# A change to a kernel

A Trainium2 kernel in Tile. Each change is traced through the code before it is run; then its result is given, and at the end why.

## The inputs

From the reference program:

~~~python
kernel_name = 'mk_hybrid_d1_jaxref_r8_64bb93'
~~~

The reference program's inputs, by name, type and shape:

~~~text
L0_attn_a_x: float32 [8, 512, 128]
L0_attn_a_Wq: float32 [128, 128]
L0_attn_a_Wk: float32 [128, 128]
L0_attn_a_Wv: float32 [128, 128]
L0_attn_a_Wb: float32 [16, 128]
L0_attn_a_Wo: float32 [128, 128]
L0_attn_a_conv_q: float32 [128, 4]
L0_attn_a_conv_k: float32 [128, 4]
L0_attn_a_conv_v: float32 [128, 4]
L0_attn_a_o_norm_w: float32 [8]
L0_attn_b_Wq: float32 [128, 128]
L0_attn_b_Wk: float32 [128, 128]
L0_attn_b_Wv: float32 [128, 128]
L0_attn_b_Wo: float32 [128, 128]
L0_attn_b_bo: float32 [128]
L0_ffn_Wg: float32 [128, 8]
L0_ffn_W1: float32 [8, 128, 256]
L0_ffn_W2: float32 [8, 256, 128]
~~~

## The kernel

This version passes the check below.

~~~python
from contextlib import ExitStack
import concourse.bass as bass
import concourse.tile as tile
from concourse import mybir
from concourse.masks import make_identity
from concourse._compat import with_exitstack
F32 = mybir.dt.float32
AF = mybir.ActivationFunctionType
ALU = mybir.AluOpType
AX = mybir.AxisListType
PSUM = bass.MemoryType.PSUM
DRAM = bass.MemoryType.DRAM
P = 128
NH = 16
HD = 8
NB = 8
CH = 128
HB = 4
NE = 8
NF = 256
V1 = HD + 1
SUB = 8
STAGGER = 6
LN_EPS = 1e-5
ATT_A_EPS = 1e-6
ATT_B_EPS = 1e-5
@with_exitstack
def kernel_body(
    ctx: ExitStack,
    tc: tile.TileContext,
    x: bass.AP,
    a_wT: bass.AP,
    a_woT: bass.AP,
    a_conv: bass.AP,
    a_onorm: bass.AP,
    b_wT: bass.AP,
    b_woT: bass.AP,
    b_bo: bass.AP,
    f_wg: bass.AP,
    f_w1: bass.AP,
    f_w2: bass.AP,
    out: bass.AP,
):
    nc = tc.nc
    B, T, D = x.shape
    NCH = T // CH
    const = ctx.enter_context(tc.tile_pool(name="const", bufs=1))
    dram = ctx.enter_context(tc.tile_pool(name="dram", bufs=2, space=DRAM))
    xp = ctx.enter_context(tc.tile_pool(name="xp", bufs=4))
    work = ctx.enter_context(tc.tile_pool(name="work", bufs=2))
    small = ctx.enter_context(tc.tile_pool(name="small", bufs=4))
    conv = ctx.enter_context(tc.tile_pool(name="conv", bufs=2))
    pair = ctx.enter_context(tc.tile_pool(name="pair", bufs=1))
    rec = ctx.enter_context(tc.tile_pool(name="rec", bufs=2))
    ffn = ctx.enter_context(tc.tile_pool(name="ffn", bufs=3))
    lin = ctx.enter_context(tc.tile_pool(name="lin", bufs=2))
    ps_tr = ctx.enter_context(tc.tile_pool(name="ps_tr", bufs=2, space=PSUM))
    ps_mm = ctx.enter_context(tc.tile_pool(name="ps_mm", bufs=2, space=PSUM))
    ps_h = ctx.enter_context(tc.tile_pool(name="ps_h", bufs=2, space=PSUM))
    ps_y = ctx.enter_context(tc.tile_pool(name="ps_y", bufs=2, space=PSUM))
    def psum_mm(name):
        return ps_mm.tile([P, 512], F32, tag="mm", name=name)
    wa = const.tile([P, 3 * D + NH], F32, name="wa")
    nc.sync.dma_start(wa, a_wT)
    cw = const.tile([P, 3, 4], F32, name="cw")
    nc.scalar.dma_start(cw, a_conv)
    woa = const.tile([P, D], F32, name="woa")
    nc.scalar.dma_start(woa, a_woT)
    onw = const.tile([P, 1], F32, name="onw")
    nc.scalar.dma_start(onw, a_onorm)
    wg = const.tile([P, NE], F32, name="wg")
    nc.scalar.dma_start(wg, f_wg)
    w1 = const.tile([P, NE, NF], F32, name="w1")
    w2 = const.tile([P, 2 * NE, D], F32, name="w2")
    wb = const.tile([P, 3 * D], F32, name="wb")
    wob = const.tile([P, D], F32, name="wob")
    bob = const.tile([P, D], F32, name="bob")
    def load_later_weights():
        nc.scalar.dma_start(w1, f_w1.rearrange("e d f -> d e f"))
        nc.scalar.dma_start(w2, f_w2.rearrange("e (c p) d -> p (e c) d", p=P))
        nc.scalar.dma_start(wb, b_wT)
        nc.scalar.dma_start(wob, b_woT)
        nc.scalar.dma_start(bob, b_bo.to_broadcast([P, D]))
    ident = const.tile([P, P], F32, name="ident")
    make_identity(nc, ident)
    woan = const.tile([P, D], F32, name="woan")
    nc.vector.tensor_scalar(woan, woa, onw, None, ALU.mult)
    tri = const.tile([P, P], F32, name="tri")
    nc.gpsimd.memset(tri, 1.0)
    nc.gpsimd.affine_select(
        out=tri, in_=tri, compare_op=ALU.is_ge, fill=0.0, base=0, pattern=[[1, P]], channel_multiplier=-1
    )
    hmask = const.tile([P, NH, V1], F32, name="hmask")
    nc.gpsimd.memset(hmask, 1.0)
    nc.gpsimd.affine_select(
        out=hmask, in_=hmask, compare_op=ALU.is_ge, fill=0.0, base=0,
        pattern=[[-HD, NH], [0, V1]], channel_multiplier=1,
    )
    nc.gpsimd.affine_select(
        out=hmask, in_=hmask, compare_op=ALU.is_ge, fill=0.0, base=HD - 1,
        pattern=[[HD, NH], [0, V1]], channel_multiplier=-1,
    )
    rank = const.tile([P, HB, NE], F32, name="rank")
    for e in range(NE):
        nc.vector.memset(rank[:, :, e : e + 1], float(NE - e))
    mhalf = const.tile([P, HB], F32, name="mhalf")
    nc.vector.memset(mhalf, -0.5)
    tail = const.tile([P, 3, NB, 3], F32, name="tail")
    nc.vector.memset(tail, 0.0)
    sbd = const.tile([P, NB, NH * V1], F32, name="sbd")
    xts = {}
    def layer_norm(xt, name):
        st = small.tile([P, HB, 6], F32, tag="st", name=f"st_{name}")
        mv = small.tile([P, HB, 2], F32, tag="mv", name=f"mv_{name}")
        for j in range(HB):
            nc.vector.bn_stats(st[:, j, :], xt[:, j, :])
            nc.vector.bn_aggr(mv[:, j, :], st[:, j, :])
        rs = small.tile([P, HB], F32, tag="rs", name=f"rs_{name}")
        nc.vector.tensor_scalar(rs, mv[:, :, 1], LN_EPS, None, ALU.add)
        nc.gpsimd.tensor_tensor(rs, rs, mhalf, ALU.pow)
        xn = work.tile([P, HB, D], F32, tag="xn", name=f"xn_{name}")
        for j in range(HB):
            nc.gpsimd.tensor_scalar(
                xn[:, j, :], xt[:, j, :], mv[:, j, 0:1], rs[:, j : j + 1], ALU.subtract, ALU.mult
            )
        return xn
    def transposed(src, pool, tag, name):
        pt = ps_tr.tile([P, HB * P], F32, tag="tr", name=f"pt_{name}")
        for j in range(HB):
            nc.tensor.transpose(pt[:, j * P : (j + 1) * P], src[:, j, :], ident)
        dst = pool.tile([P, HB * P], F32, tag=tag, name=f"{tag}_{name}")
        nc.scalar.copy(dst, pt)
        return dst
    def delta_rule(c, carry):
        scr = dram.tile([3, NB, NH * HD, CH], F32, tag="scr", name=f"scr_{c}")
        scb = dram.tile([NB, NH, CH], F32, tag="scb", name=f"scb_{c}")
        for hf in range(2):
            n = f"a{c}_{hf}"
            b0 = hf * HB
            xt = xp.tile([P, HB, D], F32, tag="x", name=f"x_{n}")
            xts[c, hf] = xt
            nc.sync.dma_start(
                xt, x[b0 : b0 + HB, c * CH : (c + 1) * CH, :].rearrange("b t d -> t b d")
            )
            yield
            xn = layer_norm(xt, n)
            yield
            xnT = transposed(xn, work, "xnT", n)
            yield
            for s in range(3):
                pp = psum_mm(f"pp_{n}_{s}")
                nc.tensor.matmul(pp, wa[:, s * D : (s + 1) * D], xnT, start=True, stop=True)
                raw = conv.tile([P, HB, CH + 3], F32, tag="raw", name=f"raw_{n}_{s}")
                tl = tail[:, s, b0 : b0 + HB, :]
                nc.vector.tensor_copy(raw[:, :, 0:3], tl)
                nc.scalar.copy(raw[:, :, 3 : CH + 3], pp.rearrange("p (b t) -> p b t", b=HB))
                if c + 1 < NCH:
                    nc.vector.tensor_copy(tl, raw[:, :, CH : CH + 3])
                y = conv.tile([P, HB, CH], F32, tag="y", name=f"y_{n}_{s}")
                nc.vector.tensor_scalar(y, raw[:, :, 0:CH], cw[:, s, 0:1], None, ALU.mult)
                for k in range(1, 4):
                    nc.vector.scalar_tensor_tensor(
                        y, raw[:, :, k : k + CH], cw[:, s, k : k + 1], y, ALU.mult, ALU.add
                    )
                ya = conv.tile([P, HB, CH], F32, tag="ya", name=f"ya_{n}_{s}")
                nc.scalar.activation(ya, y, AF.Silu)
                nc.sync.dma_start(scr[s, b0 : b0 + HB].rearrange("b c t -> c b t"), ya)
                yield
            pb = psum_mm(f"pb_{n}")
            nc.tensor.matmul(pb[:NH, :], wa[:, 3 * D :], xnT, start=True, stop=True)
            bt = conv.tile([NH, HB, CH], F32, tag="bt", name=f"bt_{n}")
            nc.scalar.activation(bt, pb[:NH, :].rearrange("p (b t) -> p b t", b=HB), AF.Sigmoid)
            nc.sync.dma_start(scb[b0 : b0 + HB].rearrange("b h t -> h b t"), bt)
            yield
        qk = pair.tile([P, 2, HD, CH], F32, tag="qk", name=f"qk_{c}")
        vv = pair.tile([P, HD, CH], F32, tag="vo", name=f"vv_{c}")
        be = pair.tile([P, CH], F32, tag="be", name=f"be_{c}")
        for s, dst in ((0, qk[:, 0]), (1, qk[:, 1]), (2, vv)):
            nc.sync.dma_start(dst, scr[s].rearrange("b (h d) t -> (b h) d t", d=HD))
        nc.sync.dma_start(be, scb.rearrange("b h t -> (b h) t"))
        yield
        sq = pair.tile([P, 2, CH, HD], F32, tag="t8", name=f"sq_{c}")
        for s in range(2):
            nc.gpsimd.tensor_tensor(sq[:, s].rearrange("p t d -> p d t"), qk[:, s], qk[:, s], ALU.mult)
        nrm = pair.tile([P, 2, CH], F32, tag="nrm", name=f"nrm_{c}")
        nc.vector.tensor_reduce(nrm, sq, AX.X, ALU.add)
        nc.vector.tensor_scalar(nrm[:, 0], nrm[:, 0], ATT_A_EPS * ATT_A_EPS, float(HD), ALU.max, ALU.mult)
        nc.vector.tensor_scalar(nrm[:, 1], nrm[:, 1], ATT_A_EPS * ATT_A_EPS, None, ALU.max)
        nc.scalar.activation(nrm, nrm, AF.Sqrt)
        nc.vector.reciprocal(nrm, nrm)
        qkn = pair.tile([P, 2, CH, HD], F32, tag="qkn", name=f"qkn_{c}")
        for s in (1, 0):
            nc.vector.tensor_tensor(
                qkn[:, s].rearrange("p t d -> p d t"), qk[:, s],
                nrm[:, s].unsqueeze(1).to_broadcast([P, HD, CH]), ALU.mult,
            )
        qn, kn = qkn[:, 0], qkn[:, 1]
        yield
        nbe = pair.tile([P, CH], F32, tag="nbe", name=f"nbe_{c}")
        nc.vector.tensor_scalar(nbe, be, -1.0, None, ALU.mult)
        W = pair.tile([P, CH, 2 * HD], F32, tag="t8", name=f"W_{c}")
        nc.vector.tensor_tensor(
            W[:, :, 0:HD], kn, nbe.unsqueeze(2).to_broadcast([P, CH, HD]), ALU.mult
        )
        nc.vector.tensor_tensor(
            W[:, :, HD:].rearrange("p t m -> p m t"), vv,
            be.unsqueeze(1).to_broadcast([P, HD, CH]), ALU.mult,
        )
        Wp = W.rearrange("p (s i) d -> p s i d", i=2)
        knp = kn.rearrange("p (s i) d -> p s i d", i=2)
        qnp = qn.rearrange("p (s i) d -> p s i d", i=2)
        NS = CH // 2
        pr = pair.tile([P, NS, HD], F32, tag="pr", name=f"pr_{c}")
        nc.vector.tensor_tensor(pr, Wp[:, :, 1, 0:HD], knp[:, :, 0, :], ALU.mult)
        kk = pair.tile([P, NS], F32, tag="kk", name=f"kk_{c}")
        nc.vector.tensor_reduce(kk, pr, AX.X, ALU.add)
        w01 = pair.tile([P, NS, 2 * HD], F32, tag="t4", name=f"w01_{c}")
        nc.vector.tensor_tensor(
            w01, Wp[:, :, 0, :], kk.unsqueeze(2).to_broadcast([P, NS, 2 * HD]), ALU.mult
        )
        nc.vector.tensor_tensor(Wp[:, :, 1, :], Wp[:, :, 1, :], w01, ALU.add)
        pq = pair.tile([P, NS, HD], F32, tag="pr", name=f"pq_{c}")
        nc.gpsimd.tensor_tensor(pq, qnp[:, :, 0, :], knp[:, :, 0, :], ALU.mult)
        qk0 = pair.tile([P, NS], F32, tag="qk0", name=f"qk0_{c}")
        nc.vector.tensor_reduce(qk0, pq, AX.X, ALU.add)
        yield
        vn = pair.tile([P, NS, 2, HD], F32, tag="vn", name=f"vn_{c}")
        o = pair.tile([P, CH, HD], F32, tag="vo", name=f"o_{c}")
        op = o.rearrange("p (s i) m -> p s i m", i=2)
        for g in range(NS // SUB):
            s0 = g * SUB
            st = rec.tile([P, SUB + 1, 3, HD, HD], F32, tag="st", name=f"st_{c}_{g}")
            pj = rec.tile([P, SUB, 2, HD, V1], F32, tag="pj", name=f"pj_{c}_{g}")
            nc.gpsimd.tensor_copy(pj[:, :, :, :, HD], Wp[:, s0 : s0 + SUB, :, HD:])
            if carry[0] is None:
                nc.vector.memset(st[:, 0, 2], 0.0)
            else:
                nc.vector.tensor_copy(st[:, 0, 2], carry[0])
            for s in range(SUB):
                S = st[:, s, 2]
                nc.vector.tensor_tensor(
                    pj[:, s, :, :, 0:HD],
                    S.unsqueeze(1).to_broadcast([P, 2, HD, HD]),
                    Wp[:, s0 + s, :, 0:HD].unsqueeze(2).to_broadcast([P, 2, HD, HD]),
                    ALU.mult,
                )
                nc.vector.tensor_reduce(vn[:, s0 + s], pj[:, s], AX.X, ALU.add)
                nc.vector.tensor_tensor(
                    st[:, s, 0:2],
                    vn[:, s0 + s].unsqueeze(3).to_broadcast([P, 2, HD, HD]),
                    knp[:, s0 + s].unsqueeze(2).to_broadcast([P, 2, HD, HD]),
                    ALU.mult,
                )
                nc.vector.tensor_reduce(
                    st[:, s + 1, 2], st[:, s].rearrange("p i m d -> p m d i"), AX.X, ALU.add
                )
                yield
            carry[0] = st[:, SUB, 2]
            for i in range(2):
                po = rec.tile([P, SUB, HD, HD], F32, tag="po", name=f"po_{c}_{g}_{i}")
                nc.gpsimd.tensor_tensor(
                    po, st[:, i : i + SUB, 2],
                    qnp[:, s0 : s0 + SUB, i, :].unsqueeze(2).to_broadcast([P, SUB, HD, HD]),
                    ALU.mult,
                )
                nc.vector.tensor_reduce(op[:, s0 : s0 + SUB, i, :], po, AX.X, ALU.add)
            yield
        oc = pair.tile([P, NS, HD], F32, tag="pr", name=f"oc_{c}")
        nc.vector.tensor_tensor(
            oc, vn[:, :, 0, :], qk0.unsqueeze(2).to_broadcast([P, NS, HD]), ALU.mult
        )
        nc.vector.tensor_tensor(op[:, :, 0, :], op[:, :, 0, :], oc, ALU.add)
        so = pair.tile([P, CH, HD], F32, tag="t4", name=f"so_{c}")
        nc.gpsimd.tensor_tensor(so, o, o, ALU.mult)
        rms = pair.tile([P, CH], F32, tag="rms", name=f"rms_{c}")
        nc.vector.tensor_reduce(rms, so, AX.X, ALU.add)
        nc.vector.tensor_scalar(rms, rms, 1.0 / HD, ATT_A_EPS, ALU.mult, ALU.add)
        nc.scalar.activation(rms, rms, AF.Sqrt)
        nc.vector.reciprocal(rms, rms)
        on = pair.tile([P, HD, CH], F32, tag="t4", name=f"on_{c}")
        nc.vector.tensor_tensor(
            on.rearrange("p m t -> p t m"), o, rms.unsqueeze(2).to_broadcast([P, CH, HD]), ALU.mult
        )
        sco = dram.tile([NB, NH * HD, CH], F32, tag="sco", name=f"sco_{c}")
        nc.sync.dma_start(sco.rearrange("b (h m) t -> (b h) m t", m=HD), on)
        oTs[c] = []
        for hf in range(2):
            oT = work.tile([P, HB, CH], F32, tag="oT", name=f"oT_{c}_{hf}", bufs=4)
            nc.sync.dma_start(oT, sco[hf * HB : (hf + 1) * HB].rearrange("b c t -> c b t"))
            oTs[c].append(oT)
        yield
    oTs = {}
    def add_projected(xt, lhsT, w, name):
        po = psum_mm(f"po_{name}")
        for j in range(HB):
            nc.tensor.matmul(po[:, j * D : (j + 1) * D], lhsT[:, j], w, start=True, stop=True)
        nc.vector.tensor_tensor(xt, xt, po.rearrange("p (b d) -> p b d", b=HB), ALU.add)
    def routed(xn, name):
        xnT = transposed(xn, work, "xnT", name)
        pl = psum_mm(f"pl_{name}")
        for j in range(HB):
            nc.tensor.matmul(
                pl[:, j * NE : (j + 1) * NE], xnT[:, j * P : (j + 1) * P], wg, start=True, stop=True
            )
        shape = [P, HB, NE]
        def tl(tag):
            return small.tile(shape, F32, tag=tag, name=f"{tag}_{name}", bufs=2)
        def row(tag):
            return small.tile([P, HB], F32, tag=tag, name=f"{tag}_{name}", bufs=2)
        def over_experts(r):
            return r.unsqueeze(2).to_broadcast(shape)
        lg = tl("lg")
        nc.vector.tensor_copy(lg, pl[:, 0 : HB * NE].rearrange("p (b e) -> p b e", b=HB))
        mx = row("mx")
        nc.vector.tensor_reduce(mx, lg, AX.X, ALU.max)
        nc.vector.tensor_tensor(lg, lg, over_experts(mx), ALU.subtract)
        p1 = tl("p1")
        nc.scalar.activation(p1, lg, AF.Exp)
        z = row("z")
        nc.vector.tensor_reduce(z, p1, AX.X, ALU.add)
        nc.vector.reciprocal(z, z)
        nc.vector.tensor_tensor(p1, p1, over_experts(z), ALU.mult)
        def first_of_largest(p, k):
            m = row(f"m{k}")
            nc.vector.tensor_reduce(m, p, AX.X, ALU.max)
            hot = tl(f"hot{k}")
            nc.vector.tensor_tensor(hot, p, over_experts(m), ALU.is_ge)
            nc.vector.tensor_tensor(hot, hot, rank, ALU.mult)
            r = row(f"r{k}")
            nc.vector.tensor_reduce(r, hot, AX.X, ALU.max)
            nc.vector.tensor_tensor(hot, hot, over_experts(r), ALU.is_equal)
            return m, hot
        m1, hot1 = first_of_largest(p1, 1)
        p2 = tl("p2")
        nc.vector.scalar_tensor_tensor(p2, hot1, -2.0, p1, ALU.mult, ALU.add)
        m2, hot2 = first_of_largest(p2, 2)
        ws = row("ws")
        nc.vector.tensor_tensor(ws, m1, m2, ALU.add)
        nc.vector.reciprocal(ws, ws)
        cb = tl("cb")
        nc.vector.tensor_tensor(hot1, hot1, over_experts(m1), ALU.mult)
        nc.vector.tensor_tensor(hot2, hot2, over_experts(m2), ALU.mult)
        nc.vector.tensor_tensor(hot1, hot1, hot2, ALU.add)
        nc.vector.tensor_tensor(cb, hot1, over_experts(ws), ALU.mult)
        return cb
    def moe(xt, name):
        xn = layer_norm(xt, name)
        yield
        cb = routed(xn, name)
        yield
        py = ps_y.tile([P, HB * P], F32, tag="y", name=f"py_{name}")
        behind = []
        def second():
            i, hT = behind.pop(0)
            nc.tensor.matmul(py, w2[:, i, :], hT, start=(i == 0), stop=(i == 2 * NE - 1))
        def scaled(e):
            xs = ffn.tile([P, HB, D], F32, tag="xs", name=f"xs_{name}_{e}")
            nc.gpsimd.tensor_tensor(
                xs, xn, cb[:, :, e : e + 1].to_broadcast([P, HB, D]), ALU.mult
            )
            return transposed(xs, ffn, "xsT", f"{name}_{e}")
        xsT = scaled(0)
        for e in range(NE):
            nxt = scaled(e + 1) if e + 1 < NE else None
            for f in range(2):
                i = 2 * e + f
                ph = ps_h.tile([P, HB * P], F32, tag="h", name=f"ph_{name}_{i}")
                nc.tensor.matmul(ph, w1[:, e, f * P : (f + 1) * P], xsT, start=True, stop=True)
                hT = ffn.tile([P, HB * P], F32, tag="hT", name=f"hT_{name}_{i}")
                nc.scalar.activation(hT, ph, AF.Relu)
                behind.append((i, hT))
                if len(behind) > 1:
                    second()
            xsT = nxt
            yield
        second()
        yT = work.tile([P, HB, P], F32, tag="yT", name=f"yT_{name}")
        nc.scalar.copy(yT, py.rearrange("p (b t) -> p b t", b=HB))
        pt = ps_tr.tile([P, HB * P], F32, tag="tr", name=f"pty_{name}")
        for j in range(HB):
            nc.tensor.transpose(pt[:, j * P : (j + 1) * P], yT[:, j, :], ident)
        nc.vector.tensor_tensor(xt, xt, pt.rearrange("p (b d) -> p b d", b=HB), ALU.add)
        yield
    def linear_attention(c, hf, xt):
        n = f"b{c}_{hf}"
        G = 4
        NG = NH // G
        xn = layer_norm(xt, n)
        yield
        xnT = transposed(xn, work, "xnT", n)
        nc.gpsimd.tensor_tensor(xt, xt, bob.unsqueeze(1).to_broadcast([P, HB, D]), ALU.add)
        att = work.tile([P, HB, D], F32, tag="att", name=f"att_{n}")
        yield
        for j in range(HB):
            b = hf * HB + j
            nj = f"{n}_{j}"
            pp = psum_mm(f"pp_{nj}")
            nc.tensor.matmul(
                pp[:, 0 : 3 * D], xnT[:, j * P : (j + 1) * P], wb, start=True, stop=True
            )
            ph = lin.tile([P, 2, D], F32, tag="ph", name=f"ph_{nj}")
            mn = lin.tile([P, 2, D], F32, tag="mn", name=f"mn_{nj}")
            p2 = pp[:, 0 : 2 * D].rearrange("p (s d) -> p s d", s=2)
            nc.vector.tensor_scalar(mn, p2, 0.0, None, ALU.min)
            nc.scalar.activation(mn, mn, AF.Exp)
            nc.vector.scalar_tensor_tensor(ph, p2, 0.0, mn, ALU.max, ALU.add)
            v1 = lin.tile([P, NH, V1], F32, tag="v1", name=f"v1_{nj}")
            nc.gpsimd.memset(v1[:, :, HD : HD + 1], 1.0)
            nc.scalar.copy(
                v1[:, :, 0:HD], pp[:, 2 * D : 3 * D].rearrange("p (h d) -> p h d", d=HD)
            )
            q = ph[:, 0].rearrange("p (h d) -> p h d", d=HD)
            k = ph[:, 1].rearrange("p (h d) -> p h d", d=HD)
            kv = lin.tile([P, NH, V1, HD], F32, tag="kv", name=f"kv_{nj}")
            nc.gpsimd.tensor_tensor(
                kv,
                k.unsqueeze(2).to_broadcast([P, NH, V1, HD]),
                v1.unsqueeze(3).to_broadcast([P, NH, V1, HD]),
                ALU.mult,
            )
            yield
            qs = lin.tile([P, NH, V1, HD], F32, tag="qs", name=f"qs_{nj}")
            for g in range(NG):
                h0 = g * G
                pc = psum_mm(f"pc_{nj}_{g}")
                w = G * V1 * HD
                nc.tensor.matmul(
                    pc[:, 0:w], tri, kv[:, h0 : h0 + G].rearrange("p h e d -> p (h e d)"),
                    start=True, stop=True,
                )
                nc.vector.tensor_tensor(
                    qs[:, h0 : h0 + G],
                    pc[:, 0:w].rearrange("p (h e d) -> p h e d", h=G, e=V1),
                    q[:, h0 : h0 + G].unsqueeze(2).to_broadcast([P, G, V1, HD]),
                    ALU.mult,
                )
            nd = lin.tile([P, NH, V1], F32, tag="nd", name=f"nd_{nj}")
            nc.vector.tensor_reduce(nd, qs, AX.X, ALU.add)
            yield
            if c > 0:
                pq = ps_tr.tile([P, HB * P], F32, tag="tr", name=f"pq_{nj}")
                nc.tensor.transpose(pq[:, 0:P], ph[:, 0], ident)
                qT = lin.tile([P, P], F32, tag="qT", name=f"qT_{nj}")
                nc.scalar.copy(qT, pq[:, 0:P])
                pS = psum_mm(f"pS_{nj}")
                nc.tensor.matmul(pS[:, 0 : NH * V1], qT, sbd[:, b, :], start=True, stop=True)
                nc.vector.tensor_tensor(
                    nd, nd, pS[:, 0 : NH * V1].rearrange("p (h e) -> p h e", e=V1), ALU.add
                )
            if c + 1 < NCH:
                pu = psum_mm(f"pu_{nj}")
                nc.tensor.matmul(
                    pu[:, 0 : NH * V1], ph[:, 1], v1.rearrange("p h e -> p (h e)"),
                    start=True, stop=True,
                )
                hm = hmask.rearrange("p h e -> p (h e)")
                if c == 0:
                    nc.vector.tensor_tensor(sbd[:, b, :], pu[:, 0 : NH * V1], hm, ALU.mult)
                else:
                    up = lin.tile([P, NH * V1], F32, tag="up", name=f"up_{nj}")
                    nc.vector.tensor_tensor(up, pu[:, 0 : NH * V1], hm, ALU.mult)
                    nc.gpsimd.tensor_tensor(sbd[:, b, :], sbd[:, b, :], up, ALU.add)
            dn = lin.tile([P, NH], F32, tag="dn", name=f"dn_{nj}")
            nc.vector.tensor_scalar(dn, nd[:, :, HD], ATT_B_EPS, None, ALU.add)
            nc.vector.reciprocal(dn, dn)
            nc.vector.tensor_tensor(
                att[:, j, :].rearrange("p (h d) -> p h d", d=HD), nd[:, :, 0:HD],
                dn.unsqueeze(2).to_broadcast([P, NH, HD]), ALU.mult,
            )
            yield
        attT = transposed(att, work, "xnT", f"att_{n}")
        add_projected(xt, attT.rearrange("p (b t) -> p b t", b=HB), wob, n)
        yield
    def after_delta_rule(c, hf):
        xt = xts[c, hf]
        add_projected(xt, oTs[c][hf], woan, f"a{c}_{hf}")
        yield
        yield from moe(xt, f"f{c}_{hf}")
        yield from linear_attention(c, hf, xt)
        yield from moe(xt, f"g{c}_{hf}")
        nc.sync.dma_start(
            out[hf * HB : (hf + 1) * HB, c * CH : (c + 1) * CH, :].rearrange("b t d -> t b d"), xt
        )
    carry = [None]
    for i, _ in enumerate(delta_rule(0, carry)):
        if i == 2:
            load_later_weights()
    for c in range(NCH):
        ahead = delta_rule(c + 1, carry) if c + 1 < NCH else iter(())
        halves = [after_delta_rule(c, 0), after_delta_rule(c, 1)]
        turn, live = 0, [True, False]
        while any(live):
            for hf in range(2):
                if live[hf]:
                    live[hf] = next(halves[hf], halves) is not halves
            for _ in range(3):
                next(ahead, None)
            turn += 1
            if turn == STAGGER:
                live[1] = True
        for _ in ahead:
            pass
_OUTS = [((8, 512, 128), "float32")]
def kernel(**inputs):
    import numpy as _np
    import concourse.bacc as _bacc
    import concourse.tile as _tile
    from concourse import mybir as _mybir
    from concourse.bass_utils import run_bass_kernel_spmd as _run
    g = {k: _np.asarray(v) for k, v in inputs.items()}
    a, b, f = "L0_attn_a_", "L0_attn_b_", "L0_ffn_"
    laid = {
        "x": g[a + "x"],
        "a_wT": _np.concatenate([g[a + n].T for n in ("Wq", "Wk", "Wv", "Wb")], axis=1),
        "a_woT": g[a + "Wo"].T,
        "a_conv": _np.concatenate([g[a + n] for n in ("conv_q", "conv_k", "conv_v")], axis=1),
        "a_onorm": _np.tile(g[a + "o_norm_w"], NH)[:, None],
        "b_wT": _np.concatenate([g[b + n].T for n in ("Wq", "Wk", "Wv")], axis=1),
        "b_woT": g[b + "Wo"].T,
        "b_bo": g[b + "bo"][None, :],
        "f_wg": g[f + "Wg"],
        "f_w1": g[f + "W1"],
        "f_w2": g[f + "W2"],
    }
    nc = _bacc.Bacc("TRN2", target_bir_lowering=False, num_devices=1)
    arrays, args = {}, []
    for name, v in laid.items():
        v = _np.ascontiguousarray(v)
        arrays[f"in_{name}_dram"] = v
        args.append(nc.dram_tensor(f"in_{name}_dram", v.shape, _mybir.dt.from_np(v.dtype), kind="ExternalInput").ap())
    for i, (shape, dtype) in enumerate(_OUTS):
        dt = _mybir.dt.from_np(_np.dtype(dtype))
        args.append(nc.dram_tensor(f"out_{i}_dram", shape, dt, kind="ExternalOutput").ap())
    with _tile.TileContext(nc) as tc:
        kernel_body(tc, *args)
    r = _run(nc, [arrays], core_ids=[0])
    return r.results[0]["out_0_dram"]
~~~

## The check

Each version is built for the chip and then run in the instruction-level simulator with its race detector on. The run must end, and the outputs must be finite and agree with the reference within bounds. A version can fail by a data race, a semaphore race, a deadlock, NaN or inf, wrong values, a read of memory that it has not written, or a refusal by the build. The simulator fills memory that was never written with NaN and refuses most reads of bytes that still belong to an earlier tile. Tile gives a tile its slot at its first write; tiles of one tag take their slots in the order in which the code first writes them, while other ready work may be reordered; a deadlock over slots is found when the kernel is built.

## Change 1, to the kernel above

~~~diff
--- before.py
+++ after.py
@@ -14,13 +14,14 @@
 NH = 16
 HD = 8
 NB = 8
-CH = 128
+CH = 64
 HB = 4
 NE = 8
 NF = 256
 V1 = HD + 1
 SUB = 8
-STAGGER = 6
+TURNS = 19
+PIECES = 47
 LN_EPS = 1e-5
 ATT_A_EPS = 1e-6
 ATT_B_EPS = 1e-5
@@ -47,7 +48,7 @@
     const = ctx.enter_context(tc.tile_pool(name="const", bufs=1))
     dram = ctx.enter_context(tc.tile_pool(name="dram", bufs=2, space=DRAM))
     xp = ctx.enter_context(tc.tile_pool(name="xp", bufs=4))
-    work = ctx.enter_context(tc.tile_pool(name="work", bufs=2))
+    work = ctx.enter_context(tc.tile_pool(name="work", bufs=3))
     small = ctx.enter_context(tc.tile_pool(name="small", bufs=4))
     conv = ctx.enter_context(tc.tile_pool(name="conv", bufs=2))
     pair = ctx.enter_context(tc.tile_pool(name="pair", bufs=1))
@@ -90,6 +91,7 @@
     nc.gpsimd.affine_select(
         out=tri, in_=tri, compare_op=ALU.is_ge, fill=0.0, base=0, pattern=[[1, P]], channel_multiplier=-1
     )
+    nc.gpsimd.memset(tri[0:CH, CH:P], 0.0)
     hmask = const.tile([P, NH, V1], F32, name="hmask")
     nc.gpsimd.memset(hmask, 1.0)
     nc.gpsimd.affine_select(
@@ -131,47 +133,46 @@
         dst = pool.tile([P, HB * P], F32, tag=tag, name=f"{tag}_{name}")
         nc.scalar.copy(dst, pt)
         return dst
+    def in_units(dram, c, i):
+        return dram[:, c * CH : (c + 1) * CH, :].rearrange("(j i) t d -> i t j d", i=2)[i]
     def delta_rule(c, carry):
         scr = dram.tile([3, NB, NH * HD, CH], F32, tag="scr", name=f"scr_{c}")
         scb = dram.tile([NB, NH, CH], F32, tag="scb", name=f"scb_{c}")
-        for hf in range(2):
-            n = f"a{c}_{hf}"
-            b0 = hf * HB
-            xt = xp.tile([P, HB, D], F32, tag="x", name=f"x_{n}")
-            xts[c, hf] = xt
-            nc.sync.dma_start(
-                xt, x[b0 : b0 + HB, c * CH : (c + 1) * CH, :].rearrange("b t d -> t b d")
-            )
+        n = f"a{c}"
+        xt = xp.tile([P, HB, D], F32, tag="x", name=f"x_{n}")
+        xts[c] = xt
+        for i in range(2):
+            nc.sync.dma_start(xt[i * CH : (i + 1) * CH], in_units(x, c, i))
+        yield
+        xn = layer_norm(xt, n)
+        yield
+        xnT = transposed(xn, work, "xnT", n)
+        yield
+        for s in range(3):
+            pp = psum_mm(f"pp_{n}_{s}")
+            nc.tensor.matmul(pp, wa[:, s * D : (s + 1) * D], xnT, start=True, stop=True)
+            raw = conv.tile([P, NB, CH + 3], F32, tag="raw", name=f"raw_{n}_{s}")
+            tl = tail[:, s]
+            nc.vector.tensor_copy(raw[:, :, 0:3], tl)
+            nc.scalar.copy(raw[:, :, 3 : CH + 3], pp.rearrange("p (b t) -> p b t", b=NB))
+            if c + 1 < NCH:
+                nc.vector.tensor_copy(tl, raw[:, :, CH : CH + 3])
+            y = conv.tile([P, NB, CH], F32, tag="y", name=f"y_{n}_{s}")
+            nc.vector.tensor_scalar(y, raw[:, :, 0:CH], cw[:, s, 0:1], None, ALU.mult)
+            for k in range(1, 4):
+                nc.vector.scalar_tensor_tensor(
+                    y, raw[:, :, k : k + CH], cw[:, s, k : k + 1], y, ALU.mult, ALU.add
+                )
+            ya = conv.tile([P, NB, CH], F32, tag="ya", name=f"ya_{n}_{s}")
+            nc.scalar.activation(ya, y, AF.Silu)
+            nc.sync.dma_start(scr[s].rearrange("b c t -> c b t"), ya)
             yield
-            xn = layer_norm(xt, n)
-            yield
-            xnT = transposed(xn, work, "xnT", n)
-            yield
-            for s in range(3):
-                pp = psum_mm(f"pp_{n}_{s}")
-                nc.tensor.matmul(pp, wa[:, s * D : (s + 1) * D], xnT, start=True, stop=True)
-                raw = conv.tile([P, HB, CH + 3], F32, tag="raw", name=f"raw_{n}_{s}")
-                tl = tail[:, s, b0 : b0 + HB, :]
-                nc.vector.tensor_copy(raw[:, :, 0:3], tl)
-                nc.scalar.copy(raw[:, :, 3 : CH + 3], pp.rearrange("p (b t) -> p b t", b=HB))
-                if c + 1 < NCH:
-                    nc.vector.tensor_copy(tl, raw[:, :, CH : CH + 3])
-                y = conv.tile([P, HB, CH], F32, tag="y", name=f"y_{n}_{s}")
-                nc.vector.tensor_scalar(y, raw[:, :, 0:CH], cw[:, s, 0:1], None, ALU.mult)
-                for k in range(1, 4):
-                    nc.vector.scalar_tensor_tensor(
-                        y, raw[:, :, k : k + CH], cw[:, s, k : k + 1], y, ALU.mult, ALU.add
-                    )
-                ya = conv.tile([P, HB, CH], F32, tag="ya", name=f"ya_{n}_{s}")
-                nc.scalar.activation(ya, y, AF.Silu)
-                nc.sync.dma_start(scr[s, b0 : b0 + HB].rearrange("b c t -> c b t"), ya)
-                yield
-            pb = psum_mm(f"pb_{n}")
-            nc.tensor.matmul(pb[:NH, :], wa[:, 3 * D :], xnT, start=True, stop=True)
-            bt = conv.tile([NH, HB, CH], F32, tag="bt", name=f"bt_{n}")
-            nc.scalar.activation(bt, pb[:NH, :].rearrange("p (b t) -> p b t", b=HB), AF.Sigmoid)
-            nc.sync.dma_start(scb[b0 : b0 + HB].rearrange("b h t -> h b t"), bt)
-            yield
+        pb = psum_mm(f"pb_{n}")
+        nc.tensor.matmul(pb[:NH, :], wa[:, 3 * D :], xnT, start=True, stop=True)
+        bt = conv.tile([NH, NB, CH], F32, tag="bt", name=f"bt_{n}")
+        nc.scalar.activation(bt, pb[:NH, :].rearrange("p (b t) -> p b t", b=NB), AF.Sigmoid)
+        nc.sync.dma_start(scb.rearrange("b h t -> h b t"), bt)
+        yield
         qk = pair.tile([P, 2, HD, CH], F32, tag="qk", name=f"qk_{c}")
         vv = pair.tile([P, HD, CH], F32, tag="vo", name=f"vv_{c}")
         be = pair.tile([P, CH], F32, tag="be", name=f"be_{c}")
@@ -283,11 +284,9 @@
         )
         sco = dram.tile([NB, NH * HD, CH], F32, tag="sco", name=f"sco_{c}")
         nc.sync.dma_start(sco.rearrange("b (h m) t -> (b h) m t", m=HD), on)
-        oTs[c] = []
-        for hf in range(2):
-            oT = work.tile([P, HB, CH], F32, tag="oT", name=f"oT_{c}_{hf}", bufs=4)
-            nc.sync.dma_start(oT, sco[hf * HB : (hf + 1) * HB].rearrange("b c t -> c b t"))
-            oTs[c].append(oT)
+        oT = work.tile([P, NB, CH], F32, tag="oT", name=f"oT_{c}")
+        nc.sync.dma_start(oT, sco.rearrange("b c t -> c b t"))
+        oTs[c] = oT.rearrange("p (j i) t -> p j (i t)", i=2)
         yield
     oTs = {}
     def add_projected(xt, lhsT, w, name):
@@ -381,8 +380,8 @@
             nc.tensor.transpose(pt[:, j * P : (j + 1) * P], yT[:, j, :], ident)
         nc.vector.tensor_tensor(xt, xt, pt.rearrange("p (b d) -> p b d", b=HB), ALU.add)
         yield
-    def linear_attention(c, hf, xt):
-        n = f"b{c}_{hf}"
+    def linear_attention(c, xt):
+        n = f"b{c}"
         G = 4
         NG = NH // G
         xn = layer_norm(xt, n)
@@ -392,7 +391,6 @@
         att = work.tile([P, HB, D], F32, tag="att", name=f"att_{n}")
         yield
         for j in range(HB):
-            b = hf * HB + j
             nj = f"{n}_{j}"
             pp = psum_mm(f"pp_{nj}")
             nc.tensor.matmul(
@@ -440,26 +438,38 @@
             if c > 0:
                 pq = ps_tr.tile([P, HB * P], F32, tag="tr", name=f"pq_{nj}")
                 nc.tensor.transpose(pq[:, 0:P], ph[:, 0], ident)
-                qT = lin.tile([P, P], F32, tag="qT", name=f"qT_{nj}")
-                nc.scalar.copy(qT, pq[:, 0:P])
+                qT = lin.tile([P, 2, P], F32, tag="qT", name=f"qT_{nj}")
+                nc.gpsimd.memset(qT[:, 0, CH:], 0.0)
+                nc.gpsimd.memset(qT[:, 1, 0:CH], 0.0)
+                for i in range(2):
+                    nc.scalar.copy(
+                        qT[:, i, i * CH : (i + 1) * CH], pq[:, i * CH : (i + 1) * CH]
+                    )
                 pS = psum_mm(f"pS_{nj}")
-                nc.tensor.matmul(pS[:, 0 : NH * V1], qT, sbd[:, b, :], start=True, stop=True)
+                for i in range(2):
+                    nc.tensor.matmul(
+                        pS[:, 0 : NH * V1], qT[:, i], sbd[:, 2 * j + i, :],
+                        start=(i == 0), stop=(i == 1),
+                    )
                 nc.vector.tensor_tensor(
                     nd, nd, pS[:, 0 : NH * V1].rearrange("p (h e) -> p h e", e=V1), ALU.add
                 )
             if c + 1 < NCH:
-                pu = psum_mm(f"pu_{nj}")
-                nc.tensor.matmul(
-                    pu[:, 0 : NH * V1], ph[:, 1], v1.rearrange("p h e -> p (h e)"),
-                    start=True, stop=True,
-                )
-                hm = hmask.rearrange("p h e -> p (h e)")
+                pu = psum_mm(f"pu_{nj}")[:, 0 : 2 * NH * V1].rearrange("p (i e) -> p i e", i=2)
+                for i in range(2):
+                    nc.tensor.matmul(
+                        pu[:, i], ph[i * CH : (i + 1) * CH, 1],
+                        v1[i * CH : (i + 1) * CH].rearrange("p h e -> p (h e)"),
+                        start=True, stop=True,
+                    )
+                hm = hmask.rearrange("p h e -> p (h e)").unsqueeze(1).to_broadcast([P, 2, NH * V1])
+                sb2 = sbd[:, 2 * j : 2 * j + 2, :]
                 if c == 0:
-                    nc.vector.tensor_tensor(sbd[:, b, :], pu[:, 0 : NH * V1], hm, ALU.mult)
+                    nc.vector.tensor_tensor(sb2, pu, hm, ALU.mult)
                 else:
-                    up = lin.tile([P, NH * V1], F32, tag="up", name=f"up_{nj}")
-                    nc.vector.tensor_tensor(up, pu[:, 0 : NH * V1], hm, ALU.mult)
-                    nc.gpsimd.tensor_tensor(sbd[:, b, :], sbd[:, b, :], up, ALU.add)
+                    up = lin.tile([P, 2, NH * V1], F32, tag="up", name=f"up_{nj}")
+                    nc.vector.tensor_tensor(up, pu, hm, ALU.mult)
+                    nc.gpsimd.tensor_tensor(sb2, sb2, up, ALU.add)
             dn = lin.tile([P, NH], F32, tag="dn", name=f"dn_{nj}")
             nc.vector.tensor_scalar(dn, nd[:, :, HD], ATT_B_EPS, None, ALU.add)
             nc.vector.reciprocal(dn, dn)
@@ -471,34 +481,34 @@
         attT = transposed(att, work, "xnT", f"att_{n}")
         add_projected(xt, attT.rearrange("p (b t) -> p b t", b=HB), wob, n)
         yield
-    def after_delta_rule(c, hf):
-        xt = xts[c, hf]
-        add_projected(xt, oTs[c][hf], woan, f"a{c}_{hf}")
-        yield
-        yield from moe(xt, f"f{c}_{hf}")
-        yield from linear_attention(c, hf, xt)
-        yield from moe(xt, f"g{c}_{hf}")
-        nc.sync.dma_start(
-            out[hf * HB : (hf + 1) * HB, c * CH : (c + 1) * CH, :].rearrange("b t d -> t b d"), xt
-        )
+    def after_delta_rule(c):
+        xt = xts[c]
+        add_projected(xt, oTs[c], woan, f"a{c}")
+        yield
+        yield from moe(xt, f"f{c}")
+        yield from linear_attention(c, xt)
+        yield from moe(xt, f"g{c}")
+        for i in range(2):
+            nc.sync.dma_start(in_units(out, c, i), xt[i * CH : (i + 1) * CH])
     carry = [None]
     for i, _ in enumerate(delta_rule(0, carry)):
         if i == 2:
             load_later_weights()
-    for c in range(NCH):
+    live = []
+    for c in range(NCH + 1):
+        if c < NCH:
+            live.append(after_delta_rule(c))
         ahead = delta_rule(c + 1, carry) if c + 1 < NCH else iter(())
-        halves = [after_delta_rule(c, 0), after_delta_rule(c, 1)]
-        turn, live = 0, [True, False]
-        while any(live):
-            for hf in range(2):
-                if live[hf]:
-                    live[hf] = next(halves[hf], halves) is not halves
-            for _ in range(3):
+        done = 0
+        for turn in range(TURNS):
+            live = [one for one in live if next(one, live) is not live]
+            while done * TURNS < (turn + 1) * PIECES:
                 next(ahead, None)
-            turn += 1
-            if turn == STAGGER:
-                live[1] = True
+                done += 1
         for _ in ahead:
+            pass
+    for one in live:
+        for _ in one:
             pass
 _OUTS = [((8, 512, 128), "float32")]
 def kernel(**inputs):
~~~

### Trace

1. The hunks, in order.
- Constants: `CH` 128 to 64, so `NCH` = 8 and `NS` = 32; `TURNS`, `PIECES` replace `STAGGER`.
- `work` goes to 3 buffers.
- `tri[0:CH, CH:P]` is zeroed on GpSimd.
- `in_units` is new; one `xt` per chunk, two DMAs; `raw`, `y`, `ya`, `bt` span `NB` batches.
- One `oT` [P, 8, 64] per chunk, viewed as `p j (i t)`.
- `linear_attention` loses `hf` and `b`; `qT` becomes [P, 2, P]; `pS` accumulates two matmuls; `pu` takes two matmuls on partition halves; `sb2` and `up` are doubled.
- `out` is stored by two DMAs; the driver loop is new.

2. Layout. `"(j i) t d -> i t j d"` gives batch b = 2j+i, landing at partition 64i+t, slot j. After `transposed`, the column of `xnT` is 128j+64i+t = 64b+t, which matches `"p (b t) -> p b t", b=NB` over 512 columns. `tail` is [P, 3, NB, 3], so `tail[:, s]` fits `raw[:, :, 0:3]`. In `oT`, batch 2j+i sits at offset (2j+i)·64+t, so `lhsT[:, j]` is 128 contiguous columns in the partition order of `xt`. Both halves of `xt` are written before `layer_norm` reads them. The store uses the same view, and covers c = 0..7, i = 0..1.

3. Mask. `tri[p, f]` is 1 where f ≥ p. The block p ≥ 64, f < 64 is already 0, and the memset clears p < 64, f ≥ 64, leaving two causal 64×64 blocks. The memset follows `affine_select` on GpSimd; each core rewrites its own partitions, and the tile dependency orders the writes.

4. `qT` and `pS`. `pq[:, 0:P]` holds [feature, token]. `qT[:, 0]` gets columns 0:64 by copy and 64:128 by memset; `qT[:, 1]` gets the reverse. All 256 columns are written. The memsets target SBUF, legal for GpSimd; the copies read PSUM on ScalarE. Matmul i=0 (`start=True`) writes q·S[2j] on rows 0..63 and zeros below; i=1 adds q·S[2j+1] on rows 64..127. Both contract over all 128 partitions into the same 144 columns, with nothing between them in that bank. The sum is right.

5. Who writes `sbd`? At c=0 `sb2` for j = 0..3 covers batches 0..7. Is chunk c+1's read traced after chunk c's update? `moe` yields 11 times, `linear_attention` 2+12+1 = 15, so `after_delta_rule` has 1+11+15+11 = 38 yields, and step 39 issues the stores. Chunk c runs steps 1..19 in period c and steps 20..38 in period c+1. Attention occupies steps 13..27, with the `sbd` part for j at step 17+3j: 17, 20, 23, 26. Chunk c+1 reaches step 17+3j exactly 19 turns after chunk c does, so each update precedes the read in trace order.

6. Driver counts. `delta_rule` yields 1+1+1+3+1 = 7, then 4 more up to the recurrence (gather, norms, `qk0`: that is 3, so 10 in all), then 4 groups × 9 = 36, then 1: total 47, equal to `PIECES`. `oTs[c+1]` exists before period c+1 opens. Step 39 of chunk c runs at turn 0 of period c+2. In period 8, chunk 6 stores at turn 0 and chunk 7 runs steps 20..38; the final loop issues its stores.

7. Slots. `x` has 4 buffers. At turn 0 of period c+2, the store of chunk c is traced before the load of chunk c+3, so at most chunks c+1..c+3 are live, with c draining. `xn` has 3 buffers: one each for two live chunks and the delta rule. The longest holder is `moe`, steps 2..10 or 28..36. At turn 8 the older chunk allocates (step 28) and reads until turn 16; the younger allocates at turns 1 and 12, the delta rule at turn 0. Three are enough. `ps_y` has 2: the younger holds turns 3..11, the older turns 10..18. `xnT` in attention is held from step 14 to step 24, while the other users release theirs within a few steps. No cycle appears.

8. Space. `work` grows by about one 2 KiB slot for each of `xn`, `xnT`, `yT`, `att`, while `oT` drops from 4 to 3 slots. The `pair` tiles halve with `CH`, which frees more than that. PSUM tags and sizes are unchanged: 8 banks.

9. The `pu` matmuls. `pu` is one `psum_mm` tile, [P, 512] fp32, which is one 2 KiB bank. Matmul i=0 writes columns 0..143 and i=1 columns 144..287, both on all 128 output partitions, since `ph[..., 1]` has 128 columns. Do the written-bits spoil the data? The second `start=True` clears bits only, and nothing accumulates afterwards, so the values of i=0 stay.

10. Operand partitions of those matmuls. For i=0, `ph[0:64, 1]` and `v1[0:64]` start at partition 0; for i=1, `ph[64:128, 1]` and `v1[64:128]` start at partition 64. The Trainium skill, "TensorE: Matmul & The Clock Gate", states that the row of the tile position follows the operands' start partition, that 0/32/64/96 are legal, and that matmuls in distinct row groups run concurrently. So the operands are legal, but the two matmuls are row tiles 0 and 64, adjacent on the TensorE queue.

11. Are the two writes kept apart? The Trainium skill, "PSUM — Partial Sum Buffer", states that different row tiles may not access one bank at the same time, that software must synchronise them, and that such writes to one bank and quadrant raise a collision. Here both cover all four quadrants of the same bank. Disjoint columns give no data dependency between them, and Tile leaves two TensorE instructions with queue order alone, which does not hold across row tiles. No reader or wait stands between the two trips of `for i in range(2)`; the VectorE read `tensor_tensor(sb2, pu, hm, ...)` comes after both. The removed code had a single matmul over 128 partitions, one row tile. The pair is first met at c=0, j=0 (step 17 of chunk 0), as `c + 1 < NCH` holds, and recurs 28 times.

12. After the pair: `hm` broadcast to [P, 2, 144] matches `pu` and `sb2`; VectorE takes only one PSUM input; the GpSimd add reads SBUF only.

13. Weighing. Layout, mask, state order, slot counts and space close on the lines quoted. The one open fault is the pair of `pu[:, i]` matmuls: two row tiles writing one PSUM bank with nothing ordering them, present in the instruction stream on every schedule and reached in chunk 0. The build may reject the pair on its own check, which would be a refusal; the more likely outcome is a PSUM bank conflict reported as a data race.

Verdict before the run: it fails with a data race (chance of passing: 14 in 100).

### Result

The version failed with a data race.

~~~text
PsumBankConflict: PSUM bank conflict (core 0): PE WRITE(pu_b0_0_987) and the earlier PE WRITE(pu_b0_0_987) both use PSUM bank 2, partitions 0-31, and nothing orders them: the earlier instruction is PE instruction #110 and engine PE is only synchronized with PE instructions through #108. PSUM collision: two Tensor Engine matmuls from different row tiles (stationary operands at SBUF partitions 0 and 64, tiling mode 64x128) write the same PSUM bank quadrant (partitions 0-127 and 0-127) without ordering. The PE array runs different row tiles of one tiling mode concurrently; on trn2 this is NRT error 1004 (PSUM_COLLISION) at 4 or more fp32 columns per matmul and silently wrong sums at 1-2 columns.
Prior Instruction I-988 :  PE Matmult wait:S[DVE_49]>=406 out=[dt.float32@pu_b0_0_987_set:[[512, 128], [1, 144]]] in=[dt.float32@v1_b0_0_941_set:[[144, 64], [1, 144]], dt.float32@ph_b0_0_936_set+128:[[256, 64], [1, 128]]] start_tensor_calc=True stop_tensor_calc=True tile_size=(64, 128) tile_position=(0, 0) 
Current Instruction I-989 :  PE Matmult out=[dt.float32@pu_b0_0_987_set+144:[[512, 128], [1, 144]]] in=[dt.float32@v1_b0_0_941_set+9216:[[144, 64], [1, 144]], dt.float32@ph_b0_0_936_set+16512:[[256, 64], [1, 128]]] start_tensor_calc=True stop_tensor_calc=True tile_size=(64, 128) tile_position=(64, 0)  update:S[PE_49]+=2
~~~

## Trying a fix

Step 11 found it: I-988 at `tile_position=(0, 0)` and I-989 at `(64, 0)` are the two trips writing `pu_b0_0_987`, offsets 0 and 144, in bank 2. A repair must give each row tile its own PSUM tile.

~~~diff
--- before.py
+++ after.py
@@ -456,18 +456,18 @@
                 )
             if c + 1 < NCH:
-                pu = psum_mm(f"pu_{nj}")[:, 0 : 2 * NH * V1].rearrange("p (i e) -> p i e", i=2)
+                hm = hmask.rearrange("p h e -> p (h e)")
+                sb2 = sbd[:, 2 * j : 2 * j + 2, :]
+                up = sb2
+                if c > 0:
+                    up = lin.tile([P, 2, NH * V1], F32, tag="up", name=f"up_{nj}")
                 for i in range(2):
+                    pu = psum_mm(f"pu_{nj}_{i}")
                     nc.tensor.matmul(
-                        pu[:, i], ph[i * CH : (i + 1) * CH, 1],
+                        pu[:, 0 : NH * V1], ph[i * CH : (i + 1) * CH, 1],
                         v1[i * CH : (i + 1) * CH].rearrange("p h e -> p (h e)"),
                         start=True, stop=True,
                     )
-                hm = hmask.rearrange("p h e -> p (h e)").unsqueeze(1).to_broadcast([P, 2, NH * V1])
-                sb2 = sbd[:, 2 * j : 2 * j + 2, :]
-                if c == 0:
-                    nc.vector.tensor_tensor(sb2, pu, hm, ALU.mult)
-                else:
-                    up = lin.tile([P, 2, NH * V1], F32, tag="up", name=f"up_{nj}")
-                    nc.vector.tensor_tensor(up, pu, hm, ALU.mult)
+                    nc.vector.tensor_tensor(up[:, i], pu[:, 0 : NH * V1], hm, ALU.mult)
+                if c > 0:
                     nc.gpsimd.tensor_tensor(sb2, sb2, up, ALU.add)
             dn = lin.tile([P, NH], F32, tag="dn", name=f"dn_{nj}")
~~~

The two live `pu` tiles occupy different `ps_mm` banks, and a later tile in either bank waits for the VectorE read. The `mm` tag now has one more tile per `j`, but each is read in the same trip, so its two slots suffice and PSUM stays at 8 banks. `up` is fully written before the GpSimd add. The remaining risk is a fault in later chunks that the first message hid; the slot counts of `xsT` and `hT` just reach 3. Chance of passing: 88 in 100.

The patched version passed the check.

The run confirms in the simulator (not run on a chip) that separate `pu` tiles cure the conflict, and shows no fault behind it. "A repair must give each row tile its own PSUM tile" is too strong: a wait between the matmuls would serve, and so would an operand zeroed on the other half's partitions, so that both matmuls contract over all 128 partitions. The patch gives up the single VectorE multiply per pair and takes a second `mm` tile.

## Why change 1 failed

The deciding rule comes from the Trainium skill, "PSUM — Partial Sum Buffer": different row tiles of one tiling mode that would write one bank and quadrant need separate banks or software ordering, even at disjoint columns. Before the change one matmul over all 128 partitions, a single row tile, protected these lines. Now two live tiles never share a bank, and a slot is reused only after its VectorE read. By that page a chip would report the collision too (not run on a chip).

The trace in hindsight. The verdict before the run was right, and steps 10 and 11 decided it. Step 6 says "then 4 more"; the true count is 3 yields, as its own bracket corrects, and the total of 47 holds. The 28 of step 11 counts every pair, 7 chunks by 4 slots `j`, with the first included, so after the first the pair recurs 27 times. The result settles the doubt of step 13: the build accepted the pair and the simulator reported the conflict. The patched version changes only the `pu` block, and its pass agrees with what steps 2 to 5 conclude on layout, mask and `sbd` order. Step 7 leaves out the `ffn` slots, where `xsT` and `hT` reach 3 of 3 at turn 10, and step 8 rested on an estimate rather than a byte sum; the pass bears out both slots and space.

To carry over. When a change splits a matmul's contraction over partition ranges, look for matmuls of different row tiles that write one PSUM bank and quadrant with nothing ordering them, even at disjoint columns. Give each row tile its own bank, order the writes, or keep the contraction in one row tile.
